# A change to a kernel

A Trainium2 kernel in raw Bass. Each change is traced through the code before it is run; then its result is given, and at the end why.

## The inputs

From the reference program:

~~~python
kernel_name = 'mk_gnn_resnorm_d1_gnn_r32_4e9b6c'
_drawn_inputs = setup_inputs
def setup_inputs(seed: int=0):
    np.random.seed(seed)
    _w = jnp.asarray
    def _rec_inputs():
        import jax
        import jax.numpy as jnp
        _gk = jax.random.key(seed)
        x = -0.000202 + 1 * jax.random.normal(jax.random.fold_in(_gk, 1), (3125, 128), jnp.float32)
        _s = jax.random.randint(jax.random.fold_in(_gk, 2), (25000,), 0, 3125, jnp.int32)
        _d = jax.random.randint(jax.random.fold_in(_gk, 3), (25000,), 0, 3125, jnp.int32)
        _loop = jnp.arange(3125, dtype=jnp.int32)
        src = jnp.concatenate([_s, _d, _loop])
        dst = jnp.concatenate([_d, _s, _loop])
        _o = jnp.argsort(dst, stable=True)
        src = src[_o]
        dst = dst[_o]
        edge_attr_128 = -8.513e-05 + 0.999844 * jax.random.normal(jax.random.fold_in(_gk, 12), (53125, 128), jnp.float32)
        return (x, src, dst, edge_attr_128)
    x, src, dst, edge_attr_128 = _rec_inputs()
    def _L0_gnn_setup():
        import jax, jax.numpy as jnp
        import numpy as np
        N_NODES = 50000
        N_EDGES = 20000
        EMB = 128
        BN_EPS = 1e-05
        key = jax.random.key(seed)
        ks = jax.random.split(key, 8)
        node_feat = jax.random.normal(ks[0], (N_NODES, EMB), dtype=jnp.float32)
        edge_feat = jax.random.normal(ks[1], (N_EDGES, EMB), dtype=jnp.float32)
        src = jax.random.randint(ks[2], (N_EDGES,), 0, N_NODES, dtype=jnp.int64)
        dst = jax.random.randint(ks[3], (N_EDGES,), 0, N_NODES, dtype=jnp.int64)
        eps = jnp.zeros((1,), dtype=jnp.float32)
        W1 = jax.random.normal(ks[4], (EMB, 2 * EMB), dtype=jnp.float32) * (1.0 / np.sqrt(EMB))
        b1 = jnp.zeros((2 * EMB,), dtype=jnp.float32)
        gamma = jnp.ones((2 * EMB,), dtype=jnp.float32)
        beta = jnp.zeros((2 * EMB,), dtype=jnp.float32)
        W2 = jax.random.normal(ks[5], (2 * EMB, EMB), dtype=jnp.float32) * (1.0 / np.sqrt(2 * EMB))
        b2 = jnp.zeros((EMB,), dtype=jnp.float32)
        return {'node_feat': node_feat, 'edge_feat': edge_feat, 'src': src, 'dst': dst, 'eps': eps, 'W1': W1, 'b1': b1, 'gamma': gamma, 'beta': beta, 'W2': W2, 'b2': b2}
    _L0_gnn_all = _L0_gnn_setup()
    _L0_gnn_in = {k: v for k, v in _L0_gnn_all.items() if k in ('eps', 'W1', 'b1', 'gamma', 'beta', 'W2', 'b2')}
    del _L0_gnn_all
    return {'x': x, 'src': src, 'dst': dst, 'edge_attr_128': edge_attr_128, 'L0_gnn_eps': _L0_gnn_in['eps'], 'L0_gnn_W1': _L0_gnn_in['W1'], 'L0_gnn_b1': _L0_gnn_in['b1'], 'L0_gnn_gamma': _L0_gnn_in['gamma'], 'L0_gnn_beta': _L0_gnn_in['beta'], 'L0_gnn_W2': _L0_gnn_in['W2'], 'L0_gnn_b2': _L0_gnn_in['b2']}
def setup_inputs(seed=0):
    import zlib
    import numpy as np
    out = dict(_drawn_inputs(seed))
    spreads = {'L0_gnn_b1': (0.0, 0.1),
     'L0_gnn_gamma': (1.0, 0.2),
     'L0_gnn_beta': (0.0, 0.1),
     'L0_gnn_b2': (0.0, 0.1)}
    factors = {}
    for name, (base, spread) in spreads.items():
        noise = np.random.default_rng([zlib.crc32(name.encode()), seed]).standard_normal(out[name].shape)
        drawn = base * np.exp(spread * noise) if base else spread * noise
        out[name] = jnp.asarray(drawn.astype(out[name].dtype))
    for name, factor in factors.items():
        out[name] = (out[name] * factor).astype(out[name].dtype)
    return out
~~~

## The kernel

This version passes the check below. Parts that the changes do not touch are left out, as marked.

~~~python
import itertools
from contextlib import ExitStack
import numpy as np
import concourse.bass as bass
from concourse import mybir
ALU = mybir.AluOpType
ACT = mybir.ActivationFunctionType
AX_X = mybir.AxisListType.X
F32 = mybir.dt.float32
F16 = mybir.dt.float16
BF16 = mybir.dt.bfloat16
I32 = mybir.dt.int32
P = 128
BANK = 512
LN_EPS = 1e-5
BN_EPS = 1e-5
ROWS = 2
GROUP = P * ROWS
WIN = 20
WIN_A = 12
FROM_B = 5
WIN_B = 15
GROUPS_C = 158
BLOCKS_C = (12, 12, 17, 25, 30, 30, 22, 10)
CHUNK = 2
CHUNKS = 4
SLOTS = 7
BATCH = 4
BATCHES = 3
CARRY = 8
RING_K = 8
AHEAD = 4
BANKS_C = 3
ACC = 3
SUMS = 5
BANKS_S = 3
LAG = 2
SETTLE = 2
MARGIN = 30
SPARE = 72
LOADS = 16
PAD = 8192
PARTS = 3
FIRST = 17
SLOTS_W = (2, 6, 9, 11, 14)
SUMMED = (0, 1, 2, 3)
SPLITS_W = (19, 22, 26)
RESTS_W = (8, 11, 14, 17)
ROWS_W = (4, 7, 10, 13, 16, 20)
COLUMNS_W = (4, 22, 26, 50, 56, 62)
SCALES_W = (7, 31, 35, 58, 64, 70)
STAGES_G = (16, 48, 96)
STAGES_W = (6, 33, 54)
W_LISTS = 4
W_CLAMP = 7
W_TESTS = 72
PORT = 14
BATCHES_G = 2
KEEP = 0
KEEP_FROM = 0
ROUNDS = 16
SUM = 670
COUNT = 750
KEPT = 0
HITS = 2280
HITS_W = 16
GAP = 6
GATHER_FIRST = 20000
ACT_FROM = 5
FILL_HEAD = 14
FILLS = ((6, 2), (9, 1))
LOAD_0 = 4
def lay_out(inputs):
    x, src, dst, edge = (np.asarray(inputs[name]) for name in ("x", "src", "dst", "edge_attr_128"))
    n, d = x.shape
    e = src.shape[0]
    nt, g = -(-n // P), -(-e // GROUP)
    def listed(v):
        return np.pad(v, (0, g * GROUP - e), mode="edge").reshape(g, ROWS, P).transpose(2, 0, 1).reshape(P, g * ROWS)
    def spread(v):
        return np.broadcast_to(v, (P, v.shape[0]))
    heads = np.concatenate([listed(dst)[:, :ROWS * FIRST], listed(src)[:, :ROWS * FIRST], spread(dst[::GROUP][:FIRST])], axis=1)
    rows = np.pad(x, ((0, nt * P - n), (0, 0))).reshape(nt, P, d).transpose(1, 0, 2).reshape(P, nt * d)
    edges = np.pad(edge, ((0, g * GROUP - e), (0, 0))).reshape(g, ROWS, P, d).transpose(2, 0, 1, 3).reshape(P, g * ROWS * d)
    laid = {"x": x, "x_columns": x.T, "x_rows": rows, "src_lists": listed(src), "dst_lists": listed(dst),
            "dst_firsts": dst[::GROUP], "head_lists": heads, "edge_lists": edges}
    for name in ("L0_gnn_eps", "L0_gnn_W1", "L0_gnn_b1", "L0_gnn_gamma", "L0_gnn_beta", "L0_gnn_W2", "L0_gnn_b2"):
        laid[name] = np.asarray(inputs[name])
    return {name: np.ascontiguousarray(v) for name, v in laid.items()}
def gnn_layer(nc, E, x, xt, xp, src, dst, starts, heads, edge, eps, w1, b1, gamma, beta, w2, b2, out):
    N, D = x.shape
    H = w1.shape[1]
    HH = H // P
    NT = -(-N // P)
    NL = N - (NT - 1) * P
    NB = -(-N // BANK)
    G = -(-E // GROUP)
    GL = E - (G - 1) * GROUP
    T = G * ROWS
    GC = GROUPS_C
    NG = G - GC
    F = len(BLOCKS_C)
    ENDS = [sum(BLOCKS_C[:f + 1]) for f in range(F)]
    def nominal(g):
        return g * GROUP * N // E
    STARTS = [0] + [2 * ((nominal(g) - MARGIN) // 2) for g in ENDS[:-1]]
    CNT = 2 * -(-(nominal(GC - 1) + 1 + MARGIN + WIN) // 2)
    SIZES = [hi - lo for lo, hi in zip(STARTS, STARTS[1:] + [CNT])]
    KEYS_A = NT * WIN_A
    KEYS_B = NT * WIN_B
    KEYS_E = KEYS_B + KEYS_B % 2
    KEYS = NT * WIN
    UNITS = NT * PARTS
    def spans(c_at):
        return [c_at[g - 1] + SETTLE for g in ENDS[:-1]] + [G]
    def share(ready, w):
        for f in range(F - 1):
            if ready[f] <= w < ready[f + 1]:
                n, i = ready[f + 1] - ready[f], w - ready[f]
                return f, UNITS * i // n, UNITS * (i + 1) // n
        return 0, 0, 0
    def arrange():
        order = [(w + 1) * NG // G > w * NG // G for w in range(G)]
        total = 0
        for _ in range(ROUNDS):
            ready = spans([w for w in range(G) if not order[w]])
            step = (total - GATHER_FIRST) / (NG - 1)
            old, now, m, n, order = order, 0, 0, 0, []
            for w in range(G):
                if total:
                    gathered = n < NG - 1 and (m == GC or now >= GATHER_FIRST + n * step) or w == G - 1
                else:
                    gathered = old[w]
                f, u0, u1 = share(ready, w)
                own = SUM if gathered else SUM + COUNT + KEPT * (KEEP_FROM <= m < KEEP)
                now += max(own, HITS * (w < HITS_W)) + (u1 - u0) * (SIZES[f] + GAP)
                order.append(gathered)
                m, n = m + (not gathered), n + gathered
            total = now
        return order
    IN_WINDOW = arrange()
    C_AT = [w for w in range(G) if not IN_WINDOW[w]]
    G_AT = [w for w in range(G) if IN_WINDOW[w]]
    C_OF = {w: m for m, w in enumerate(C_AT)}
    G_OF = {w: n for n, w in enumerate(G_AT)}
    READY = spans(C_AT)
    def units(w):
        return share(READY, w)
    ROW_PIECES = [(t, t + 4) for t in range(0, NT - 5, 4)] + [(NT - 5, NT - 3), (NT - 3, NT - 1), (NT - 1, NT)]
    EARLY = STARTS[-1] // BANK
    KB = -(-GC // CARRY)
    assert D == P and H == HH * P and 0 < GL and GC % 2 == 0 and ENDS[-1] == GC and BANK == 4 * P
    assert KEYS <= BANK and max(SIZES) <= BANK and C_AT[0] == 0 and G_AT[-1] == G - 1 and GC % CHUNK == 0
    assert NG > SLOTS and 4 * (NB - 1) + 1 == NT
    def width(b):
        return min(BANK, N - b * BANK)
    def rows_of(t):
        return NL if t == NT - 1 else P
    out_v = out.rearrange("p (t d) -> p t d", d=D)
    with ExitStack() as ctx:
        def sb(name, shape, dt=F32):
            return ctx.enter_context(nc.sbuf_tensor(name, shape, dt))
        def sem(name):
            return ctx.enter_context(nc.semaphore(name))
        big = sb("big", [P, NT * CNT // 2])
        at = [0]
        def part(n):
            v = big[:, at[0]:at[0] + n]
            at[0] += n
            assert at[0] <= NT * CNT // 2
            return v
        cnt = big[:, :].bitcast(F16).rearrange("p (t n) -> p t n", t=NT)
        hT = part(HH * N).rearrange("p (h n) -> p h n", h=HH)
# ... lines 174 to 187 left out
        def corner(i, n):
            end = ((NT - i) * CNT - SPARE) // 2
            return big[:, end - n:end]
        LAP = E // N
        LAPS = -(-G // LAP)
        assert E == N * LAP and GROUP % LAP * (LAP - 1) < LAP
        dst_l = corner(0, T).bitcast(I32)
        src_l = corner(1, GC * ROWS).bitcast(I32)
# ... lines 196 to 206 left out
        CORNER = next(m for m in range(GC) if nominal(m) + MARGIN + WIN > CNT - SPARE - 2 * (T + 1))
# ... lines 208 to 229 left out
        TESTS = 10
# ... lines 231 to 249 left out
        ps = ctx.enter_context(nc.psum_tensor("ps", [P, 8, BANK], F32))
        def sum_of(w):
            at = w % 2 * BANK // 2
            return ps[:, SUMS + w // 2 % BANKS_S, at:at + WIN]
# ... lines 254 to 265 left out
        places_made = sem("places_made")
        same_made = sem("same_made")
        last_made = sem("last_made")
        bands_made = sem("bands_made")
        head_filler_made = sem("head_filler_made")
        ident_made = sem("ident_made")
        bounds_made = sem("bounds_made")
        tests_made = sem("tests_made")
        worst_found = sem("worst_found")
        worst_shared = sem("worst_shared")
        rel_made = sem("rel_made")
        rel_gathered_made = sem("rel_gathered_made")
        first_keys_made = sem("first_keys_made")
        key_made = sem("key_made")
        carry_made = sem("carry_made")
        lows_made = sem("lows_made")
        wide_made = sem("wide_made")
        lo_made = sem("lo_made")
        path_known = sem("path_known")
        x_scaled = sem("x_scaled")
        x_rest_made = sem("x_rest_made")
        x_last_made = sem("x_last_made")
        minus_made = sem("minus_made")
        x_rest_summed = sem("x_rest_summed")
        x_rest_stored = sem("x_rest_stored")
        x_last_summed = sem("x_last_summed")
        x_last_stored = sem("x_last_stored")
        x_b2_added = sem("x_b2_added")
        spare_zeroed = sem("spare_zeroed")
        chunk_hits_made = sem("chunk_hits_made")
        slot_hits_made = sem("slot_hits_made")
        key_hits_made = sem("key_hits_made")
        carry_hits_made = sem("carry_hits_made")
        window_summed = sem("window_summed")
        window_added = sem("window_added")
        counts_made = sem("counts_made")
        counts_stored = sem("counts_stored")
        sums_complete = sem("sums_complete")
        block_multiplied = sem("block_multiplied")
        block_added = sem("block_added")
        gen_lists_loaded = sem("gen_lists_loaded")
        gen_x_loaded = sem("gen_x_loaded")
        gen_x_scaled = sem("gen_x_scaled")
        gen_sums_complete = sem("gen_sums_complete")
        gen_hidden_made = sem("gen_hidden_made")
        gen_hidden_stored = sem("gen_hidden_stored")
        gen_columns_made = sem("gen_columns_made")
        gen_iota_made = sem("gen_iota_made")
        gen_zeros_made = sem("gen_zeros_made")
        gen_edges_loaded = sem("gen_edges_loaded")
        gather_released = sem("gather_released")
        gen_rows_gathered = sem("gen_rows_gathered")
        gen_indices_staged = sem("gen_indices_staged")
        gen_messages_made = sem("gen_messages_made")
        gen_hits_made = sem("gen_hits_made")
        gen_products_made = sem("gen_products_made")
        hidden_made = sem("hidden_made")
        hidden_stored = sem("hidden_stored")
        hidden_stats_made = sem("hidden_stats_made")
        hidden_moments_made = sem("hidden_moments_made")
        deviation_made = sem("deviation_made")
        scale_steps = sem("scale_steps")
        table_warmed = sem("table_warmed")
        relu_half0_made = sem("relu_half0_made")
        half1_scaled = sem("half1_scaled")
        relu_half1_made = sem("relu_half1_made")
        rows_made = sem("rows_made")
        row_stats_made = sem("row_stats_made")
        row_moments_made = sem("row_moments_made")
        row_deviations_made = sem("row_deviations_made")
        row_inverses_made = sem("row_inverses_made")
        row_shifts_made = sem("row_shifts_made")
        rows_normalised = sem("rows_normalised")
        late_rows_normalised = sem("late_rows_normalised")
        rows_written = sem("rows_written")
        slot_gathered = [sem(f"slot_gathered{k}") for k in range(SLOTS)]
        chunk_loaded = [sem(f"chunk_loaded{a}") for a in range(CHUNKS)]
        slot_loaded = [sem(f"slot_loaded{k}") for k in range(SLOTS)]
        def upper(v):
            return v.bitcast(BF16).rearrange("p t (d two) -> p t d two", two=2)[:, :, :, 1]
        block = ctx.enter_context(nc.Block())
        edge_g = edge.rearrange("p (g c) -> p g c", c=ROWS * D)
        def pieces(b):
            return 4 * b, min(4 * b + 4, NT)
        def columns_of(g):
            return max(0, nominal(g) - MARGIN) // BANK, min(N - 1, nominal(g) + MARGIN + WIN) // BANK
        early_g = columns_of(GC)[0]
        T_ORDER = [0] + [b for i in range(NB) for b in (early_g + i, 1 + i) if (b < NB if b >= early_g else b == 1 + i)]
        T_ORDER = list(dict.fromkeys(T_ORDER))
        X_AT = list(ROWS_W)
        T_AT = list(COLUMNS_W)
        SCALE_AT = list(SCALES_W)
        SLOT_AT = list(SLOTS_W)
        CHUNK_AT = [CHUNK * c - (5 if c < 12 else 6 if c == 12 else 7) for c in range(3, GC // CHUNK)]
        W_WEIGHTS = 40
        assert len(SLOT_AT) == SLOTS - 2 and len(set(CHUNK_AT)) == len(CHUNK_AT)
        SUM_B = list(SUMMED)
        SPLIT_B = [b for b in range(NB) if b not in SUM_B]
        SPLIT_AT = list(SPLITS_W)
        REST_AT = list(RESTS_W)
        LAST_AT = [w + 2 for w in REST_AT]
        def store_of(w):
            return next(m for m in range(GC) if C_AT[m] >= w)
        assert len(SPLIT_AT) == len(SPLIT_B) and len(REST_AT) == len(SUM_B) and G % 2 == 0 and LAG == 2 and len(T_AT) == len(SCALE_AT) == len(X_AT) == NB - 1 and CHUNKS == 4
        STAGES = list(STAGES_G) + [GC]
        def stage_of(g):
            return next(k for k, end in enumerate(STAGES) if g < end)
        assert all(width(b) == BANK for b in SUM_B) and LAST_AT[-1] < READY[1]
        def load_from(g):
            return 0 if g < LOAD_0 else max(LOAD_0, g - g % LOADS)
        def load_to(g):
            return LOAD_0 if g < LOAD_0 else min(g - g % LOADS + LOADS, GC)
        assert G_AT[0] > 1 and W_CLAMP < min(G_AT[0], C_AT[LOADS]) + LAG
        def light(w):
            return w in G_OF or C_OF[w] % BATCH == BATCH - 1
        def lights(w, n):
            return list(itertools.islice((v for v in range(w, G) if light(v)), n))
        PLACES_AT, CARRY_AT, KEYS_AT = zip(*(lights(w, 3) for w in STAGES_W))
        TEST_AT = lights(W_TESTS, 15)[::2]
        ADD_AT = [next(w for w in range(READY[f] + 1, G) if light(w)) for f in range(1, F - 1)] + [G + 1]
        W_LAST = W_TESTS - 2
        assert FIRST == STAGES[0] + 1 and STAGES[0] == LOADS and LOAD_0 <= LOADS
        assert W_LISTS + 1 < G_AT[0]
        TEST_F = next(f for f in range(1, F) if READY[f] + 8 > TEST_AT[-1])
        W_WORST = READY[TEST_F] + 8
        W_SHARED = W_WORST + 4
        assert TEST_AT[-1] < W_WORST and W_SHARED + 2 < READY[TEST_F + 1]
        assert TEST_AT[-1] + LAG < C_AT[CORNER] and W_LISTS < PLACES_AT[0] and KEYS_AT[-1] < W_TESTS
        @block.sync
        def _(sp):
            sp.dma_start(heads_l, heads).then_inc(heads_loaded, 16)
            def rows_piece(b):
                t0, t1 = pieces(b)
                sp.dma_start(xN[:, t0:t1, :], xp[:, t0 * D:t1 * D].rearrange("p (t d) -> p t d", d=D)).then_inc(x_loaded[b], 16)
            def columns_piece(b):
                v = slice(b * BANK, b * BANK + width(b))
                sp.dma_start(aggT[:, v], xt[:, v]).then_inc(columns_loaded[b], 16)
            def chunk(c):
                sp.dma_start(ebuf[:, c % CHUNKS, :, :],
                             edge_g[:, c * CHUNK:(c + 1) * CHUNK, :]).then_inc(chunk_loaded[c % CHUNKS], 16)
            def slot(n):
                sp.dma_start(egat[:, n % SLOTS, :], edge_g[:, GC + n, :]).then_inc(slot_loaded[n % SLOTS], 16)
            chunk(0)
            slot(0)
            columns_piece(T_ORDER[0])
            sp.dma_start(firsts[:, LOADS:G], starts[LOADS:G].unsqueeze(0)).then_inc(firsts_loaded, 16)
            chunk(1)
            sp.dma_start(dst_l, dst).then_inc(lists_loaded, 16)
            sp.dma_start(starts_l, starts.unsqueeze(0).to_broadcast([P, G])).then_inc(lists_loaded, 16)
            chunk(2)
            slot(1)
            sp.dma_start(src_l, src[:, 0:GC * ROWS]).then_inc(lists_loaded, 16)
            rows_piece(0)
            for w in range(G):
                if w in X_AT:
                    sp.wait_ge(window_summed, w + 1)
                    rows_piece(1 + X_AT.index(w))
                if w in T_AT:
                    sp.wait_ge(window_summed, w + 1)
                    columns_piece(T_ORDER[1 + T_AT.index(w)])
                if w in SLOT_AT:
                    sp.wait_ge(window_summed, w + 1)
                    slot(2 + SLOT_AT.index(w))
                if w in G_OF:
                    if G_OF[w] + SLOTS < NG:
                        sp.wait_ge(window_summed, w + 1)
                        slot(G_OF[w] + SLOTS)
                elif C_OF[w] in CHUNK_AT:
                    sp.wait_ge(window_summed, w + 1)
                    chunk(3 + CHUNK_AT.index(C_OF[w]))
                if w == W_WEIGHTS:
                    sp.dma_start(w1_sb[:, :], w1).then_inc(weights_loaded, 16)
                    sp.dma_start(w2_sb[:, :, :], w2.rearrange("(h p) d -> p h d", p=P)).then_inc(weights_loaded, 16)
                    for k, v in enumerate((b1, gamma, beta)):
                        sp.dma_start(col[:, k, :], v.rearrange("(h p) -> p h", p=P),
                                     allow_slow_non_contiguous=True).then_inc(weights_loaded, 16)
                    sp.dma_start(b2_l[:, :], b2.unsqueeze(0).to_broadcast([P, D])).then_inc(b2_loaded, 16)
            sp.wait_ge(path_known, 1)
            flag = sp.value_load(wide[0:1, 0:1], min_val=0, max_val=1)
            with sp.If(flag != 0):
                def group(g):
                    sp.dma_start(ebuf[:, 0, 0, :], edge_g[:, g, :]).then_inc(gen_edges_loaded, 16)
                sp.wait_ge(window_summed, G)
                sp.wait_ge(block_multiplied, F)
                sp.dma_start(dst_again, dst).then_inc(gen_lists_loaded, 16)
                sp.dma_start(src_again, src).then_inc(gen_lists_loaded, 16)
                sp.wait_ge(hidden_stored, NB * HH)
                for b in range(NB):
                    v = slice(b * BANK, b * BANK + width(b))
                    sp.dma_start(aggT[:, v], xt[:, v]).then_inc(gen_x_loaded, 16)
                group(0)
                with sp.Fori(1, G) as g:
                    sp.wait_ge(gen_messages_made, g * 2)
                    group(g)
            for t0, t1 in ROW_PIECES[:6]:
                sp.wait_ge(rows_normalised, t1)
                sp.dma_start(out_v[:, t0:t1, :], oN[:, t0:t1, :]).then_inc(rows_written, 16)
            t0, t1 = ROW_PIECES[6]
            sp.wait_ge(late_rows_normalised, t1 - t0)
            sp.dma_start(out_v[:, t0:t1, :], oN[:, t0:t1, :]).then_inc(rows_written, 16)
            sp.wait_ge(rows_normalised, NT - 2)
# ... lines 467 to 469 left out
        def _(pool):
# ... lines 471 to 486 left out
            def gather(to, ix, op=ALU.bypass):
                pool.sem_inc(gather_released, 1)
                return nc.gpsimd.indirect_dma_start(to, None, x[:, :], bass.IndirectOffsetOnAxis(ap=ix, axis=0),
                                                    compute_op=op)
            pool.wait_ge(sources_loaded, 16)
# ... lines 492 to 518 left out
        def _(act):
# ... lines 520 to 526 left out
            def scale_x(b, scaled):
                v = aggT[:, b * BANK:b * BANK + width(b)]
                nc.scalar.activation(v, v, ACT.Copy, scale=eps_1[:, 1:2]).then_inc(scaled, 1)
            def store(made, stored):
                for n in range(NB * HH):
                    b, h = n // HH, n % HH
                    act.wait_ge(made, n + 1)
                    nc.scalar.activation(hT[:, h, b * BANK:b * BANK + width(b)], ps[:, n % BANKS_C, 0:width(b)],
                                         ACT.Identity, bias=col[:, 0, h:h + 1]).then_inc(stored, 1)
# ... lines 536 to 538 left out
            for m in range(GC):
                if m == load_from(m):
                    act.wait_ge(lows_made, 2 if m < LOADS else 4)
                    n = load_to(m) - m
                    regs = [act.alloc_register(f"first_act{m + i}") for i in range(n)]
                    act.load(regs, firsts[0:1, m:m + n])
                    lows = [nc.snap(r, donate=True, min_val=0, max_val=CNT - WIN) for r in regs]
                for i in range(len(SUM_B)):
                    t0, t1 = pieces(SUM_B[i])
                    if store_of(REST_AT[i]) == m:
                        act.wait_ge(x_rest_summed, i + 1)
                        nc.scalar.activation(xr[:, t0:t1, :], ps[:, ACC + 1, :].rearrange("p (t d) -> p t d", d=D),
                                             ACT.Copy).then_inc(x_rest_stored, 1)
                    if store_of(LAST_AT[i]) == m:
                        act.wait_ge(x_last_summed, i + 1)
                        nc.scalar.activation(x3[:, t0:t1, :], ps[:, ACC + 1, :].rearrange("p (t d) -> p t d", d=D),
# ... lines 555 to 588 left out
            def deviation(a):
                t0, t1 = ROW_PIECES[a]
                r = rows_of(t1 - 1)
                act.wait_ge(row_moments_made, t1)
                nc.scalar.activation(lsd[0:r, t0:t1], lag[0:r, t0:t1, 1], ACT.Sqrt,
                                     bias=epsc[0:r, 1:2]).then_inc(row_deviations_made, 1)
            def normalise(a):
                t0, t1 = ROW_PIECES[a]
                r = rows_of(t1 - 1)
                act.wait_ge(row_shifts_made, a + 1)
                for t in range(t0, t1):
                    k = (t - t0) * D
                    nc.scalar.activation(oN[0:r, t, :], ps[0:r, (a + 4) % 8, k:k + D], ACT.Identity,
                                         scale=lrs[0:r, t:t + 1], bias=lnb[0:r, t:t + 1]).then_inc(rows_normalised, 1)
# ... lines 603 to 609 left out
        def _(pe):
            def fill(bank, n, v=iota_b[:, :]):
                for _ in range(n):
                    nc.tensor.matmul(ps[:, bank, 0:KEYS_B], v[:, 0:P], v[:, 0:KEYS_B], start=True, stop=True,
                                     skip_group_check=True)
# ... lines 615 to 617 left out
            def sum_rest(i):
                b = SUM_B[i]
                t0, t1 = pieces(b)
                pe.wait_ge(x_loaded[b], 16)
                if i == 0:
                    pe.wait_ge(minus_made, 1)
                if i > 0:
                    pe.wait_ge(x_last_stored, i)
                nc.tensor.matmul(ps[:, ACC + 1, :], ident[:, :], xN[:, t0:t1, :].rearrange("p t d -> p (t d)"),
                                 start=True, stop=False, skip_group_check=True)
                nc.tensor.matmul(ps[:, ACC + 1, :].rearrange("p (t d) -> p t d", d=D), minus, upper(xN[:, t0:t1, :]),
                                 start=False, stop=False, skip_group_check=True).then_inc(x_rest_summed, 1)
            def sum_last(i):
                t0, t1 = pieces(SUM_B[i])
                pe.wait_ge(x_rest_stored, i + 1)
                nc.tensor.matmul(ps[:, ACC + 1, :].rearrange("p (t d) -> p t d", d=D), minus, upper(xr[:, t0:t1, :]),
                                 start=False, stop=True, skip_group_check=True).then_inc(x_last_summed, 1)
            def hidden(n0, n1, complete, made, stored):
                for n in range(n0, n1):
                    b, h = n // HH, n % HH
                    pe.wait_ge(complete, b + 1)
                    if n >= BANKS_C:
                        pe.wait_ge(stored, n - BANKS_C + 1)
                    nc.tensor.matmul(ps[:, n % BANKS_C, 0:width(b)], w1_sb[:, h * P:(h + 1) * P],
                                     aggT[:, b * BANK:b * BANK + width(b)], start=True,
                                     stop=True).then_inc(made, 1)
            def multiply(f, u0, u1):
                for u in range(u0, u1):
                    t, n = u // PARTS, u % PARTS
                    if f == 0 and u % (4 * PARTS) == 0:
                        if t // 4 in SPLIT_B:
                            pe.wait_ge(x_rest_made, SPLIT_B.index(t // 4) + 1)
                            pe.wait_ge(x_last_made, SPLIT_B.index(t // 4) + 1)
                        else:
                            pe.wait_ge(x_last_stored, SUM_B.index(t // 4) + 1)
                    if u == 0 and f == TEST_F + 1:
                        pe.wait_ge(path_known, 1)
                    if u == 0:
                        pe.wait_ge(counts_stored, ENDS[f])
                        if f >= 2:
                            pe.wait_ge(block_added, f - 1)
                    part_v = x3[:, t, :] if n == 2 else upper((xN, xr)[n][:, t:t + 1, :])[:, 0, :]
                    last = nc.tensor.matmul(ps[:, ACC + f % 2, 0:SIZES[f]], part_v,
                                            cnt[:, t, STARTS[f]:STARTS[f] + SIZES[f]], start=(u == 0),
# ... lines 662 to 664 left out
            def edge_sum(w, j, rows_v, hits_v):
                c0, n = (0, WIN_A) if j == 0 else (FROM_B, WIN_B)
                last = nc.tensor.matmul(sum_of(w)[:, c0:c0 + n], rows_v[:, j * D:(j + 1) * D], hits_v[:, 0:n],
                                        start=(w % 2 == 0 and j == 0), stop=(j == ROWS - 1),
                                        skip_group_check=True)
                if j == ROWS - 1:
                    last.then_inc(window_summed, 1)
            def counted(m):
                return ps[:, m % BANKS_C, 0:KEYS].rearrange("p (t n) -> p t n", n=WIN)
# ... lines 674 to 687 left out
            def counts_b(m):
                nc.tensor.matmul(counted(m)[:, :, FROM_B:WIN], hit_l[:, m % RING_K, 1, :],
                                 hit_k[:, m % RING_K, KEYS_A:KEYS_A + KEYS_B].rearrange("p (t n) -> p t n", n=WIN_B),
                                 start=False, stop=True, skip_group_check=True).then_inc(counts_made, 1)
            for w in range(G):
                f, u0, u1 = units(w)
                ua = u0 + (u1 - u0 + 1) // 2
                multiply(f, u0, ua)
                if w % 2 == 0 and w >= 2 * BANKS_S:
                    pe.wait_ge(window_added, w - 2 * BANKS_S + 2)
                if w in G_OF:
# ... lines 699 to 705 left out
                    h = n % BATCH * ROWS
                else:
                    m = C_OF[w]
                    a = m // CHUNK % CHUNKS
# ... lines 710 to 716 left out
                edge_sum(w, 0, rows_v, hits[:, h, :])
                if w in REST_AT:
                    sum_rest(REST_AT.index(w))
                if w in LAST_AT:
                    sum_last(LAST_AT.index(w))
                if w in C_OF:
                    counts_a(C_OF[w])
                else:
                    multiply(f, ua, u1)
                edge_sum(w, 1, rows_v, hits[:, h + 1, :])
# ... lines 727 to 739 left out
            def preload(a0, a1):
                for a in range(a0, a1):
                    t0, t1 = ROW_PIECES[a]
                    r = rows_of(t1 - 1)
                    nc.tensor.matmul(ps[0:r, (a + 4) % 8, 0:(t1 - t0) * D], ident[0:r, 0:r],
                                     xN[0:r, t0:t1, :].rearrange("p t d -> p (t d)"), start=True, stop=False,
                                     skip_group_check=True)
            def products():
                for a, (t0, t1) in enumerate(ROW_PIECES):
                    b = t0 // 4
                    pe.wait_ge(relu_half0_made, b + 1 + max(0, b + 1 - ACT_FROM))
                    pe.wait_ge(relu_half1_made, min(b + 1, ACT_FROM))
                    for t in range(t0, t1):
                        r = rows_of(t)
                        k = (t - t0) * P
                        for h in range(HH):
                            last = nc.tensor.matmul(ps[0:r, (a + 4) % 8, k:k + D], hT[:, h, t * P:t * P + r], w2_sb[:, h, :],
                                                    start=False, stop=(h == HH - 1), skip_group_check=True)
                    last.then_inc(rows_made, 1)
# ... lines 759 to 792 left out
        def _(dve):
# ... lines 794 to 797 left out
            nc.vector.memset(over[:, :], -1.0).then_inc(bounds_made, 1)
            for k, v in enumerate((WIN_A - 1, WIN - 1, WIN, -1, 0, 0, FROM_B)):
                nc.vector.memset(limit[:, k:k + 1], float(v)).then_inc(bounds_made, 1)
            dst_g = dst_l.rearrange("p (g t) -> p g t", t=ROWS)
# ... lines 802 to 808 left out
            def nearness(g0, g1, made=rel_made):
                n = g1 - g0
                ends, firsts_p = (dst_g, starts_l) if g0 else (dst_hg, starts_h)
                nc.vector.tensor_tensor(rel_g[:, g0:g1, :], ends[:, g0:g1, :],
                                        firsts_p[:, g0:g1].unsqueeze(2).to_broadcast([P, n, ROWS]),
                                        ALU.subtract).then_inc(made, 1)
            def stage_places(k):
                g0, g1 = ([0] + STAGES)[k:k + 2]
                nearness(g0, g1)
                nc.vector.tensor_scalar(hi_g[:, g0:g1, :], (src_g if g0 else src_hg)[:, g0:g1, :], 7, None,
                                        ALU.arith_shift_right).then_inc(places_made, 1)
            def stage_keys(k):
# ... lines 821 to 828 left out
                nc.vector.scalar_tensor_tensor(out=lo[:, ROWS * g0:ROWS * g1, :],
                                               in0=hi[:, ROWS * g0:ROWS * g1].unsqueeze(2).to_broadcast([P, ROWS * n, 2]),
                                               scalar=float(-P),
                                               in1=(src_l if g0 else src_h)[:, ROWS * g0:ROWS * g1].unsqueeze(2).to_broadcast([P, ROWS * n, 2]),
                                               op0=ALU.mult, op1=ALU.add).then_inc(lo_made, 1)
            def stage_carry(k):
                g0, g1 = ([0] + STAGES)[k:k + 2]
                dve.wait_ge(places_made, k + 1)
                ends, firsts_p = (dst_g, starts_l) if g0 else (dst_hg, starts_h)
                nc.vector.tensor_tensor(same[:, g0:g1], ends[:, g0:g1, 1], firsts_p[:, g0 + 1:g1 + 1],
                                        ALU.is_equal).then_inc(same_made, 1)
                dve.wait_ge(same_made, k + 1)
                nc.vector.scalar_tensor_tensor(out=carry[:, g0:g1], in0=hi_g[:, g0:g1, 1], scalar=1.0, in1=same[:, g0:g1],
                                               op0=ALU.add, op1=ALU.mult).then_inc(carry_made, 1)
            def clamp(v, g0, g1, done):
                low = firsts[:, g0:g1]
                nc.vector.tensor_tensor(low, v, least_first[:, g0:g1], ALU.max).then_inc(lows_made, 1)
                dve.wait_ge(lows_made, done + 1)
                nc.vector.tensor_tensor(low, low, most_first[:, g0:g1], ALU.min).then_inc(lows_made, 1)
            rel_s = rel[:, :].rearrange("p (g t) -> p t g", t=ROWS)
            def find(k, v, op):
                nc.vector.tensor_reduce(found[:, k:k + 1], v, AX_X, op).then_inc(tests_made, 1)
            def find_first_rows():
                dve.wait_ge(rel_made, len(STAGES))
                dve.wait_ge(rel_gathered_made, 1)
                find(0, rel_s[:, 0, :], ALU.max)
                find(5, rel_s[:, 0, :], ALU.min)
            def find_second_rows():
                find(1, rel_s[:, 1, :], ALU.max)
                find(6, rel_s[:, 1, :], ALU.min)
            def find_gaps():
                nc.vector.tensor_tensor(gap, starts_l[:, 1:G], starts_l[:, 0:G - 1], ALU.subtract).then_inc(tests_made, 1)
                dve.wait_ge(tests_made, 5)
                find(2, gap, ALU.max)
            def find_past(t, done):
                dve.wait_ge(tests_made, done)
                nc.vector.tensor_tensor(past, rel_s[:, t, 0:GC], gap[:, 0:GC], ALU.subtract).then_inc(tests_made, 1)
                dve.wait_ge(tests_made, done + 1)
                find(3 + t, past, ALU.max)
            def find_strays():
                dve.wait_ge(lows_made, 4)
                nc.vector.tensor_tensor(strays, starts_l[0:1, :], firsts[:, :], ALU.not_equal).then_inc(tests_made, 1)
                dve.wait_ge(bounds_made, 11)
                dve.wait_ge(tests_made, 11)
                nc.vector.tensor_reduce(over[0:1, 7:8], strays, AX_X, ALU.max).then_inc(tests_made, 1)
                nc.vector.tensor_copy(over[0:1, 8:9], starts_l[0:1, 0:1]).then_inc(tests_made, 1)
            def find_worst():
                nc.vector.tensor_tensor(over[:, 0:5], found[:, 0:5], limit[:, 0:5], ALU.subtract).then_inc(tests_made, 1)
                nc.vector.tensor_tensor(over[:, 5:7], limit[:, 5:7], found[:, 5:7], ALU.subtract).then_inc(tests_made, 1)
                dve.wait_ge(tests_made, 15)
                nc.vector.tensor_reduce(over[:, TESTS:TESTS + 1], over[:, 0:TESTS], AX_X, ALU.max).then_inc(worst_found, 1)
                dve.wait_ge(worst_found, 1)
                nc.vector.tensor_scalar(over[:, TESTS + 1:TESTS + 2], over[:, TESTS:TESTS + 1], 0.5, None,
                                        ALU.is_gt).then_inc(worst_found, 1)
            def hits(r, n, to):
                near = r.rearrange("p (g t) -> p g t", t=ROWS).unsqueeze(3).to_broadcast([P, n, ROWS, WIN_B])
                return nc.vector.tensor_tensor(to[:, 0:n * ROWS, :].rearrange("p (g t) c -> p g t c", t=ROWS),
                                               iota_w[:, :, :].unsqueeze(1).to_broadcast([P, n, ROWS, WIN_B]), near, ALU.is_equal)
            def hits_c(b):
                if b >= BATCHES:
                    dve.wait_ge(window_summed, C_AT[BATCH * (b - BATCHES + 1) - 1] + 1)
                n = min(BATCH, GC - b * BATCH)
                dve.wait_ge(rel_made, stage_of(b * BATCH + n - 1) + 1)
                hits(rel[:, ROWS * b * BATCH:ROWS * (b * BATCH + n)], n, hit_c[:, b % BATCHES, :, :]).then_inc(chunk_hits_made, 1)
            def hits_g(b):
                if b >= BATCHES_G:
                    dve.wait_ge(window_summed, G_AT[BATCH * (b - BATCHES_G + 1) - 1] + 1)
                g = GC + b * BATCH
                n = min(BATCH, G - 1 - g)
                if n:
                    last = hits(rel[:, ROWS * g:ROWS * (g + n)], n, hit_g[:, b % BATCHES_G, :, :])
                if g + BATCH >= G:
                    dve.wait_ge(last_made, 2)
                    last = hits(rel_last[:, :], 1, hit_g[:, b % BATCHES_G, n * ROWS:, :])
                last.then_inc(slot_hits_made, 1)
            def hits_k(m, sum_between=None):
                r = m % RING_K
                if m == RING_K - 2:
# ... lines 907 to 912 left out
                def pairs(v):
                    return v.rearrange("p (n two) -> p n two", two=2)
                keys = key[:, 2 * m:2 * m + 4, :].rearrange("p (g j) two -> p g j two", j=ROWS)
                nc.vector.tensor_tensor(hit_k[:, r:r + 2, 0:KEYS_A].rearrange("p g (n two) -> p g n two", two=2),
                                        pairs(iota_k[:, 0:KEYS_A]).unsqueeze(1).to_broadcast([P, 2, KEYS_A // 2, 2]),
                                        keys[:, :, 0, :].unsqueeze(2).to_broadcast([P, 2, KEYS_A // 2, 2]),
                                        ALU.is_equal).then_inc(first_keys_made, 1)
                if sum_between:
                    add_sum(*sum_between)
                if m < PORT:
                    dve.wait_ge(first_keys_made, m // 2 + 1)
                nc.vector.tensor_tensor(hit_k[:, r:r + 2, KEYS_A:KEYS_A + KEYS_E].rearrange("p g (n two) -> p g n two", two=2),
                                        pairs(iota_b[:, :]).unsqueeze(1).to_broadcast([P, 2, KEYS_E // 2, 2]),
                                        keys[:, :, 1, :].unsqueeze(2).to_broadcast([P, 2, KEYS_E // 2, 2]),
                                        ALU.is_equal)
                nc.vector.tensor_tensor(hit_l[:, r:r + 2, :, :].rearrange("p g j (n two) -> p (g j) n two", two=2),
                                        pairs(iota_k[:, 0:P]).unsqueeze(1).to_broadcast([P, 2 * ROWS, P // 2, 2]),
                                        lo[:, 2 * m:2 * m + 4, :].unsqueeze(2).to_broadcast([P, 2 * ROWS, P // 2, 2]),
                                        ALU.is_equal).then_inc(key_hits_made, 2)
            def hits_n(b):
                if b >= 2:
                    dve.wait_ge(counts_made, CARRY * (b - 1) + 1)
                n = min(CARRY, GC - b * CARRY)
                dve.wait_ge(carry_made, stage_of(b * CARRY + n - 1) + 1)
                k = carry[:, b * CARRY:b * CARRY + n]
                nc.vector.tensor_tensor(hit_n[:, b % 2, 0:n, :], iota_c[:, 0:n, :],
                                        k.unsqueeze(2).to_broadcast([P, n, NT]), ALU.is_equal
                                        ).then_inc(carry_hits_made, 1)
            def rest(b):
                t0, t1 = pieces(b)
                dve.wait_ge(x_loaded[b], 16)
                nc.vector.tensor_tensor(xr[:, t0:t1, :], xN[:, t0:t1, :], upper(xN[:, t0:t1, :]),
                                        ALU.subtract).then_inc(x_rest_made, 1)
            def part_3(b):
                t0, t1 = pieces(b)
                v = xr[:, t0:t1, :]
                dve.wait_ge(x_rest_made, SPLIT_B.index(b) + 1)
                nc.vector.tensor_tensor(x3[:, t0:t1, :], v, upper(v), ALU.subtract).then_inc(x_last_made, 1)
            def add_block(f, done):
                dve.wait_ge(block_multiplied, f + 1)
                dve.wait_ge(window_added, done)
                v = aggT[:, STARTS[f]:STARTS[f] + SIZES[f]]
                nc.vector.tensor_tensor(v, v, ps[:, ACC + f % 2, 0:SIZES[f]], ALU.add).then_inc(block_added, 1)
            def add_sum(v, g, first):
                b0, b1 = columns_of(g)
                if v < 4 * NB or b0 != b1:
                    dve.wait_ge(x_scaled, max(T_ORDER.index(b) for b in range(b0, b1 + 1)) + 1)
                if v % 2 == 0:
                    dve.wait_ge(window_summed, v + 2)
                if v > 0:
                    dve.wait_ge(window_added, v)
                to = aggT[:, bass.ds(first, WIN)]
                nc.vector.tensor_tensor(to, to, sum_of(v), ALU.add).then_inc(window_added, 1)
            def compares(w):
                return w in C_OF and C_OF[w] % 2 == 0 and C_OF[w] + AHEAD < GC
            BUSY = {*PLACES_AT, *CARRY_AT, *KEYS_AT, *TEST_AT, *ADD_AT, *SPLIT_AT, W_LAST, W_SHARED}
            dve.wait_ge(constants_made, 2)
            nc.vector.tensor_scalar(ident[:, :], ident[:, :], 0.0, None, ALU.is_equal).then_inc(ident_made, 1)
            dve.wait_ge(ident_made, 1)
            nc.vector.tensor_scalar(minus, ident[:, :], -1.0, None, ALU.mult).then_inc(minus_made, 1)
            dve.wait_ge(heads_loaded, 16)
            stage_places(0)
            dve.wait_ge(bands_made, 2)
            dve.wait_ge(iotas_made, 4)
            hits_c(0)
            stage_keys(0)
            hits_k(0)
            clamp(starts_h[0:1, 0:LOADS], 0, LOADS, 0)
            stage_carry(0)
            hits_n(0)
            hits_k(2)
            second = None
            for w in range(G + LAG):
                kept, second = second, None
                for v in (w - LAG - 1, w - LAG) if w > LAG and (w - LAG) % 2 == 1 else ():
                    if v in C_OF:
                        g = C_OF[v]
                        n = g - load_from(g)
                        if n == 0:
                            dve.wait_ge(lows_made, 2 if g < LOADS else 4)
                            regs_c = [dve.alloc_register(f"first_c{g}_{i}") for i in range(load_to(g) - g)]
                            dve.load(regs_c, firsts[0:1, g:g + len(regs_c)])
                            lows_c = [nc.snap(r, donate=True, min_val=0, max_val=N - 1) for r in regs_c]
                        first = lows_c[n]
                    else:
                        g = GC + G_OF[v]
                        n = g % LOADS
                        if n == 0:
                            passed = 0
                        elif G_OF[v] == 0:
                            passed = n
                        if n == passed:
                            dve.wait_ge(lows_made, 4)
                            regs_g = [dve.alloc_register(f"first_g{g}_{i}") for i in range(LOADS - passed)]
                            dve.load(regs_g, firsts[0:1, g:g + LOADS - passed])
                            lows_g = [nc.snap(r, donate=True, min_val=0, max_val=N - 1) for r in regs_g]
                        first = lows_g[n - passed]
                    if v == w - LAG - 1:
                        add_sum(v, g, first)
                    else:
                        second = (v, g, first)
                assert kept is None or second is None
                second = second or kept
                if w in C_OF:
                    m = C_OF[w]
                    if m % 2 == 0 and m + AHEAD < GC:
                        hits_k(m + AHEAD, second)
                        second = None
                    if m % BATCH == 1 and m + BATCH - 1 < GC:
                        hits_c(m // BATCH + 1)
                    if m % CARRY == CARRY // 2 and m // CARRY + 1 < KB:
                        hits_n(m // CARRY + 1)
                elif w in G_OF and G_OF[w] % BATCH == 1 and G_OF[w] + BATCH - 1 < NG:
                    hits_g(G_OF[w] // BATCH + 1)
                if second and (w in BUSY or not compares(w + 1)):
                    add_sum(*second)
                    second = None
                if w in PLACES_AT:
                    stage_places(PLACES_AT.index(w) + 1)
                if w in CARRY_AT:
                    stage_carry(CARRY_AT.index(w) + 1)
                if w in KEYS_AT:
                    stage_keys(KEYS_AT.index(w) + 1)
                if w == W_LISTS:
                    dve.wait_ge(lists_loaded, 48)
                    nearness(GC, G, rel_gathered_made)
                if w == W_LISTS + 1:
                    dve.wait_ge(rel_gathered_made, 1)
                    hits_g(0)
                if w == W_CLAMP:
                    dve.wait_ge(firsts_loaded, 16)
                    clamp(firsts[:, LOADS:G], LOADS, G, 2)
                if w in SPLIT_AT:
                    rest(SPLIT_B[SPLIT_AT.index(w)])
                if w - 1 in SPLIT_AT:
                    part_3(SPLIT_B[SPLIT_AT.index(w - 1)])
                if w == W_LAST:
                    dve.wait_ge(constants_made, 1)
                    nc.vector.tensor_scalar(pads[:, :], pads[:, :], float(GL), float(-PAD), ALU.is_ge,
                                            ALU.mult).then_inc(last_made, 1)
                    dve.wait_ge(last_made, 1)
                    nc.vector.tensor_tensor(rel_last[:, :], rel[:, T - ROWS:T], pads[:, :], ALU.add).then_inc(last_made, 1)
                if w == TEST_AT[0]:
                    find_first_rows()
                if w == TEST_AT[1]:
                    find_second_rows()
                if w == TEST_AT[2]:
                    find_gaps()
                if w == TEST_AT[3]:
                    find_past(0, 6)
                if w == TEST_AT[4]:
                    find_past(1, 8)
                if w == TEST_AT[5]:
                    find_strays()
                if w == TEST_AT[6]:
                    find_worst()
                if w == TEST_AT[7]:
                    nc.vector.memset(cnt[:, :, CNT - SPARE:CNT], 0.0).then_inc(spare_zeroed, 1)
                if w == W_SHARED:
                    dve.wait_ge(worst_shared, 1)
                    nc.vector.tensor_scalar(wide[:, :], ps[:, ACC + (TEST_F + 1) % 2, 0:1], 0.5, None,
                                            ALU.is_gt).then_inc(wide_made, 1)
                    dve.wait_ge(wide_made, 1)
                    nc.vector.memset(tick[:, 0:1], 0.0).then_inc(path_known, 1)
                if w in ADD_AT:
                    add_block(ADD_AT.index(w), (w - LAG + 1) // 2 * 2)
                    if w == ADD_AT[F - 2]:
                        dve.wait_ge(block_added, F - 1)
                        nc.vector.memset(tick[:, 1:2], 0.0).then_inc(sums_complete, EARLY)
            def hidden_stats(stored):
                for n in range(NB * HH):
                    b, h = n // HH, n % HH
                    dve.wait_ge(stored, n + 1)
                    nc.vector.bn_stats(bst[:, h, b, :],
                                       hT[:, h, b * BANK:b * BANK + width(b)]).then_inc(hidden_stats_made, 1)
            def last_sums():
                add_block(F - 1, G)
                dve.wait_ge(block_added, F)
                nc.vector.memset(tick[:, 0:1], 0.0).then_inc(sums_complete, NB - EARLY)
            dve.wait_ge(path_known, 1)
            flag = dve.value_load(wide[0:1, 0:1], min_val=0, max_val=1)
            with dve.If(flag == 0):
                last_sums()
                hidden_stats(hidden_stored)
            with dve.Else():
                last_sums()
                dve.wait_ge(gen_lists_loaded, 32)
                nc.vector.memset(zeros, 0.0).then_inc(gen_zeros_made, 1)
                nc.vector.tensor_copy(dcol, dst_again).then_inc(gen_columns_made, 1)
                dve.wait_ge(gen_columns_made, 1)
                nc.vector.tensor_tensor(dcol[:, T - ROWS:T], dcol[:, T - ROWS:T], pads[:, :],
                                        ALU.add).then_inc(gen_columns_made, 1)
                dve.wait_ge(gen_columns_made, 2)
                dve.wait_ge(gen_iota_made, 1)
                dve.wait_ge(gen_x_scaled, NB)
                with dve.Fori(0, G) as g:
                    dve.wait_ge(gen_edges_loaded, g * 16 + 16)
                    dve.wait_ge(gen_rows_gathered, g * 32 + 32)
                    for j in range(ROWS):
                        dve.wait_ge(gen_products_made, g * ROWS + (j + 1))
                        nc.vector.tensor_tensor(msg[:, j, :], ebuf[:, 0, 0, j * D:(j + 1) * D], grow[:, j, :],
                                                ALU.add).then_inc(gen_messages_made, 1)
                        for b in range(NB):
                            last = nc.vector.tensor_scalar(hit_all[:, b, :], iota_n, float(b * BANK),
# ... lines 1117 to 1137 left out
            for b in range(ACT_FROM):
# ... lines 1139 to 1143 left out
                dve.wait_ge(half1_scaled, b + 1)
                nc.vector.tensor_scalar(hb, r, 0.0, None, ALU.max).then_inc(relu_half1_made, 1)
            def stats(a):
                t0, t1 = ROW_PIECES[a]
                r = rows_of(t1 - 1)
                dve.wait_ge(rows_made, a + 1)
                for t in range(t0, t1):
                    k = (t - t0) * D
                    nc.vector.bn_stats(lst[0:r, t, :], ps[0:r, (a + 4) % 8, k:k + D]).then_inc(row_stats_made, 1)
            def moments(a):
                t0, t1 = ROW_PIECES[a]
                r = rows_of(t1 - 1)
                for t in range(t0, t1):
                    dve.wait_ge(row_stats_made, t + 1)
                    nc.vector.bn_aggr(lag[0:r, t, :], lst[0:r, t, :]).then_inc(row_moments_made, 1)
            def shifts(a):
                t0, t1 = ROW_PIECES[a]
                r = rows_of(t1 - 1)
                dve.wait_ge(row_deviations_made, a + 1)
                nc.vector.reciprocal(lrs[0:r, t0:t1], lsd[0:r, t0:t1]).then_inc(row_inverses_made, 1)
                dve.wait_ge(row_inverses_made, a + 1)
                nc.vector.scalar_tensor_tensor(out=lnb[0:r, t0:t1], in0=lag[0:r, t0:t1, 0], scalar=-1.0,
                                               in1=lrs[0:r, t0:t1], op0=ALU.mult,
                                               op1=ALU.mult).then_inc(row_shifts_made, 1)
# ... lines 1168 to 1179 left out
def kernel(**inputs):
# ... lines 1181 to 1186 left out
    for name, a in lay_out(inputs).items():
        arrays[f"in_{name}_dram"] = a
        args.append(nc.dram_tensor(f"in_{name}_dram", a.shape, _mybir.dt.from_np(a.dtype), kind="ExternalInput").ap())
    n, d = inputs["x"].shape
    nt = -(-n // P)
    out = nc.dram_tensor("out_0_dram", (P, nt * d), _mybir.dt.float32, kind="ExternalOutput").ap()
# ... lines 1193 to 1197 left out
~~~

## The check

Each version is built for the chip and then run in the instruction-level simulator with its race detector on. The run must end, and the outputs must be finite and agree with the reference within bounds. A version can fail by a data race, a semaphore race, a deadlock, NaN or inf, wrong values, a read of memory that it has not written, or a refusal by the build. The simulator fills memory that was never written with NaN and refuses most reads of bytes that still belong to an earlier tile. The race detector takes semaphore waits and drains, with what follows from them, as order. Queue order serves between TensorE's matmuls and transposes, except in the row-tile case below; on another engine it does not order a compute instruction's write after an earlier compute instruction's read, whatever the distance. It also counts as data races, when nothing orders them, two engines on one PSUM bank and 32-partition quadrant, reads included; two matmuls from different row tiles of one tiling mode into one bank and quadrant; and two Pool instructions in which different Q7 cores both read or both write the same 16 partitions, the cores being counted from each operand's start partition. A wait on an engine's compute instruction covers its earlier compute instructions. Most reads of SBUF or PSUM bytes last written under another tensor's name are refused, padding included.

## Change 1, to the kernel above

~~~diff
--- before.py
+++ after.py
@@ -45,7 +45,7 @@
 SLOTS_W = (2, 6, 9, 11, 14)
 SUMMED = (0, 1, 2, 3)
 SPLITS_W = (19, 22, 26)
-RESTS_W = (8, 11, 14, 17)
+RESTS_W = (8, 12, 16, 20)
 ROWS_W = (4, 7, 10, 13, 16, 20)
 COLUMNS_W = (4, 22, 26, 50, 56, 62)
 SCALES_W = (7, 31, 35, 58, 64, 70)
@@ -70,6 +70,7 @@
 FILL_HEAD = 14
 FILLS = ((6, 2), (9, 1))
 LOAD_0 = 4
+W_BETWEEN = 24
 def lay_out(inputs):
     x, src, dst, edge = (np.asarray(inputs[name]) for name in ("x", "src", "dst", "edge_attr_128"))
     n, d = x.shape
@@ -363,7 +364,7 @@
         SPLIT_B = [b for b in range(NB) if b not in SUM_B]
         SPLIT_AT = list(SPLITS_W)
         REST_AT = list(RESTS_W)
-        LAST_AT = [w + 2 for w in REST_AT]
+        LAST_AT = [w + 3 for w in REST_AT]
         def store_of(w):
             return next(m for m in range(GC) if C_AT[m] >= w)
         assert len(SPLIT_AT) == len(SPLIT_B) and len(REST_AT) == len(SUM_B) and G % 2 == 0 and LAG == 2 and len(T_AT) == len(SCALE_AT) == len(X_AT) == NB - 1 and CHUNKS == 4
@@ -1013,6 +1014,9 @@
                         second = (v, g, first)
                 assert kept is None or second is None
                 second = second or kept
+                if second and w < W_BETWEEN:
+                    add_sum(*second)
+                    second = None
                 if w in C_OF:
                     m = C_OF[w]
                     if m % 2 == 0 and m + AHEAD < GC:
~~~

### Trace

1. The diff, hunk by hunk.
 - `RESTS_W` goes from (8, 11, 14, 17) to (8, 12, 16, 20). It sets the windows in which TensorE runs `sum_rest(i)` into bank `ACC + 1` = 4, and the matching ScalarE stores to `xr`.
 - `W_BETWEEN = 24` is a new constant.
 - `LAST_AT` goes from `w + 2` to `w + 3`: (10, 13, 16, 19) becomes (11, 15, 19, 23). It places `sum_last(i)` and the `x3` store that counts on `x_last_stored`.
 - In VectorE's loop a pending `second` is added before `hits_k` when `w < 24`. This touches `aggT`, `sum_of(v)` and `window_added`.

2. Last hunk: can the earlier `add_sum` wait on something behind it? `second` is formed at odd w with v = w-2. Being odd, v skips the `window_summed` wait. Its mate w-3 is even and was added directly with `dve.wait_ge(window_summed, v + 2)`, that is w-1 sums. `dve.wait_ge(window_added, v)` is met by previous adds on the same engine. The registers are loaded before the add. At odd w with a pair the tuple is consumed at once, so `hits_k(m + AHEAD, second)` gets None, which `if sum_between` handles. This closes.

3. The schedule is needed next. G = 208, NG = 50. In `arrange`, windows 0 to 8 cost 2280 each and reach 20520, so window 9 is the first at or over 20000 and is gathered. SIZES[0..6] are 150, 180, 256, 376, 452, 452, 332, giving 75 * (2198 + 42) = 168000 of block work. Own work is 50*670 + 158*1420 = 257860, and the first sixteen windows add about 15260. The total is about 441120 and the step about 8594. The second gather threshold is 28594; window 13 starts at 29640, so it is gathered. C windows are therefore 0-8 and 10-12; `C_AT[11]` = 12 and `READY[0]` = 14.

4. `READY[1]` is `C_AT[23] + 2`. From window 14 the clock stands at 31920 and each window adds some 1450 to 3060. The next thresholds are 37188, 45782, 54376 and 62970. The next gathers fall at 16, about 20 or 21, and about 25. Then `C_AT[23]` is about 28, `READY[1]` about 30, and n = `READY[1] - READY[0]` about 16. A threshold missed by a few units shifts this by one window. The assertion `LAST_AT[-1] < READY[1]` holds: 23 < 30.

5. Do the stores on ScalarE collide? `store_of` gives m = 8, 11, 14 and about 17 for REST, and 10, 13, 16 and 19 for LAST. They alternate in the order rest, last, rest, last. `sum_rest(i)` waits `x_last_stored >= i`, with `sum_last(i-1)` one window earlier in TensorE's stream (11 before 12, 15 before 16, 19 before 20). No block uses bank 4 before f = 1 at `READY[1]`. This closes.

6. Who else needs `x3` for blocks 0 to 3? In `multiply`, with `f == 0 and u % (4 * PARTS) == 0`, TensorE runs `pe.wait_ge(x_last_stored, SUM_B.index(t // 4) + 1)`. With PARTS = 3 those units are u = 0, 12, 24, 36 for blocks 0 to 3. Does each wait come after its `sum_last` in the same stream?

7. With n = 16, window 14+i covers units 75i//16 to 75(i+1)//16.
 - u = 0: window 14; `sum_last(0)` is at 11. Good.
 - u = 12: i = 2, units 9 to 14, window 16; `sum_last(1)` is at 15. Good.
 - u = 24: i = 5, units 23 to 28, window 19. `ua` = 23 + 3 = 26, so u = 24 is in `multiply(f, u0, ua)`, which precedes `edge_sum(w, 0, ...)` and `sum_last(2)` in that same window 19.
 - u = 36: i = 7, units 32 to 37, window 21; `sum_last(3)` is at window 23.

8. Consequence at window 19: TensorE waits for `x_last_stored >= 3`. Its third increment is ScalarE's store after `act.wait_ge(x_last_summed, 3)`, and that count comes from `sum_last(2)`, later in TensorE's own stream. The wait can never be met. In the old placement `sum_last` sat at 16 and 19, ahead of windows 19 and 21.

9. Does the finding survive an error in n? For n = 17, u = 24 begins the second half of window 19, whose place in a C window is partly in left-out lines. But u = 36 gives i = 8, window 22, still before 23. For n = 18 it is also window 22. For n = 19 it is window 23 with units 35 to 39 and `ua` = 37, the first half, again before `sum_last(3)`. Escaping needs n of at least 20, hence nine gathers before `C_AT[23]`; the ninth threshold lies near 88750, while about window 30 the clock stands near 65000. The cycle stands.

10. Forecast: the retimed add closes by its waits. The later `sum_last` windows put TensorE behind its own wait on `x_last_stored`, at window 19 or at the latest 23, on every schedule. A hang is expected before any output value exists.

Verdict before the run: it deadlocks (chance of passing: 3 in 100).

### Result

The version deadlocked.

~~~text
DeadlockException: Deadlock detected!
simulate(): machine quiescent with 10 timeline(s) still parked — deadlock:
  Core 0: PE waits for ACT, ACT waits for PE.
  The program has branches, so an instruction said to be still to come may never run.
  Core 0: PE is stuck at I-2623 (Matmult, kernel.py:661): x_last_stored (Sem150) is 2 and must be >= 3. ACT I-1089 (Activation, kernel.py:555) would add 1, but ACT is stuck at it; 1 more instruction would add to it.
  Core 0: ACT is stuck at I-1089 (Activation, kernel.py:555): x_last_summed (Sem149) is 2 and must be >= 3. PE I-2629 (Matmult, kernel.py:634) would add 1, but comes 4 instructions after I-2623, where PE is stuck; 1 more instruction would add to it.
  Core 0: DVE is stuck at I-5202 (EventSemaphore, just before kernel.py:966): window_summed (Sem157) is 19 and must be >= 20. PE I-2634 (Matmult, kernel.py:668) would add 1, but comes 8 instructions after I-2623, where PE is stuck; 188 more instructions would add to it.
  Core 0: SP is stuck at I-109 (DMACopy, kernel.py:400): window_summed (Sem157) is 19 and must be >= 21. PE I-2634 (Matmult, kernel.py:668) would add 1, but comes 8 instructions after I-2623, where PE is stuck; 188 more instructions would add to it.
  Core 0: PL is stuck at I-504 (EventSemaphore, just before kernel.py:490): slot_loaded3 (Sem213) is 16 and m
~~~

## Trying a fix

Steps 6 to 8 found it. PE at line 661 needs `x_last_stored` >= 3 and has 2; ACT needs `x_last_summed` 3, whose `sum_last(2)` comes 4 instructions behind PE's own wait. `RESTS_W` with `w + 3` set it off. Step 7's `sum_last(3)` slip needs mending too: the sums must precede windows 14, 16, 19, 21.

~~~diff
--- before.py
+++ after.py
@@ -46,5 +46,5 @@
 SUMMED = (0, 1, 2, 3)
 SPLITS_W = (19, 22, 26)
-RESTS_W = (8, 12, 16, 20)
+RESTS_W = (5, 9, 13, 17)
 ROWS_W = (4, 7, 10, 13, 16, 20)
 COLUMNS_W = (4, 22, 26, 50, 56, 62)
~~~

With the distance of three windows and the spacing of four kept, `sum_last` falls at 8, 12, 16 and 20, before the consumers at 14, 16, 19 and 21. Each `sum_rest` still follows the previous `sum_last` by one window, and its rows are requested after windows 4, 7 and 10 at the latest. The new risk is the earlier stores to `xr` and `x3`, whose layout is left out; a conflict there seems unlikely. Chance of passing: 86 in 100.

The patched version passed the check.

The run confirms the order and that the earlier `xr` and `x3` stores pass; it was not run on a chip, nor the `W_BETWEEN` hunk alone. The patch cures the cycle, giving up the later start: each `sum_rest` moves three windows earlier, to 5, 9, 13 and 17. "the sums must precede windows 14, 16, 19, 21" is too strict: u = 12 is `ua` in gathered window 16, so it is issued after any `sum_last` of that window. Window 21 is alike: u = 36 lies past `ua` = 35, and the window is gathered, since window 20 starts at 45778, short of 45782. The assertion on `LAST_AT[-1]` could also test this order.

## Why change 1 failed

An in-order stream cannot meet a wait whose remaining sources all depend on later instructions of the same stream; this follows from the code and the message. The passing kernel was protected by its placement: `sum_last` ran in windows 10, 13, 16 and 19. A chip would likely hang too (not run): the Trainium skill's page on hangs lists unsatisfiable semaphore waits, and its TensorE page keeps matmuls in program order.

The trace in hindsight. The forecast was right. Steps 7 and 8 decided it. Recounted, the block sizes, 441120, the step of 8594, `READY[0]` = 14 and n = 16 hold.

The result settles which wait stops first: the one for block 2, so the fallback at u = 36 in step 9 was not needed. Step 9 left the n = 17 case to left-out lines and said so; the verdict did not rest on it.

To carry over. When a producer is moved later in an engine's in-order stream, and its result returns to that stream through another engine, work out the place (here the window and half-window) of the first instruction that waits for the returned result, and check that the producer is issued before it.
